# A change to a kernel

A Trainium2 kernel in raw Bass. Each change is traced through the code before it is run; then its result is given, and at the end why.

## The inputs

From the reference program:

~~~python
kernel_name = 'mk_conv_seq_d2_conv_nchw96_d1e003'
~~~

The reference program's inputs, by name, type and shape:

~~~text
x: float32 [16, 96, 64, 64]
L0_conv_fc1_w: float32 [96, 96]
L0_conv_fc1_b: float32 [96]
L0_conv_fc1_s: float32 [96]
L0_conv_fc1_t: float32 [96]
L0_conv_ew: float32 [192, 192]
L0_conv_eb: float32 [192]
L0_conv_es: float32 [192]
L0_conv_et: float32 [192]
L0_conv_fc2_w: float32 [96, 192]
L0_conv_fc2_b: float32 [96]
L0_conv_fc2_s: float32 [96]
L0_conv_fc2_t: float32 [96]
L1_conv_w1: float32 [576, 96]
L1_conv_g1: float32 [576]
L1_conv_b1: float32 [576]
L1_conv_m1: float32 [576]
L1_conv_v1: float32 [576]
L1_conv_wd: float32 [576, 1, 3, 3]
L1_conv_gd: float32 [576]
L1_conv_bd: float32 [576]
L1_conv_md: float32 [576]
L1_conv_vd: float32 [576]
L1_conv_w2: float32 [96, 576]
L1_conv_g2: float32 [96]
L1_conv_b2: float32 [96]
L1_conv_m2: float32 [96]
L1_conv_v2: float32 [96]
~~~

## The kernel

This version passes the check below. Parts that the changes do not touch are left out, as marked.

~~~python
import concourse.bass as bass
from concourse import mybir
from contextlib import ExitStack
B, C, H, W = 16, 96, 64, 64
WS = 8
NODES = WS * WS
O = 2 * C
KN = 8
HID = 576
FULL, HALF = HID // 128, HID % 128
PAIRS = (H // WS) * (W // WS) // 2
CHUNKS = H // WS
PPC = PAIRS // CHUNKS
CW = WS * W
STRIP = 16
STRIPS = H // STRIP
SLOTS = PAIRS // STRIPS
TAPS = 9
PADW = W + 2
ONE128 = 128
NPAIRS, NSTRIPS = B * PAIRS, B * STRIPS
def valid(v, n):
    return not isinstance(v, int) or 0 <= v < n
FC1_AT = {1: 0, 2: 1, 4: 2, 5: 3}
SSQ_AT = {2: 0, 3: 1, 5: 2, 6: 3}
NORMS_AT = 7
DIAG_AT = {8: 0, 10: 1, 11: 2, 12: 3}
INV_AT = {9: 0, 11: 1, 12: 2, 13: 3}
XN_AT = {10: 0, 12: 1, 13: 2, 14: 3}
# ... lines 30 to 35 left out
TAP_COUNTS = [5, 4, 4, 6, 4, 5, 6, 6]
ORDER = ('ssq', 'fc1', 'inv', 'fc2', 'w1', 'w2')
STORE_AT = {o + 1: q for o, q in W2_AT.items() if q % 2 == 1}
FIRST = [(g, k) for k in range(1, TAPS) for g in (0, 1)]
SECOND = [(g, k) for k in range(1, TAPS) for g in (2, 3, 4)]
TAP_AT = {2 + n: (FIRST + SECOND)[sum(TAP_COUNTS[:n]):sum(TAP_COUNTS[:n + 1])]
          for n in range(SLOTS)}
def w1_slot(gr, m):
    return next(o for o, parts in W1_AT.items() if (gr, m) in parts)
def due_in(table, b, p):
    found = []
    for o in sorted(table, reverse=True):
        if (p - o) % SLOTS == 0:
            k = (p - o) // SLOTS - 2
            if valid(STRIPS * b + k, NSTRIPS):
                found.append((o, k % STRIPS, STRIPS * b + k, table[o]))
    return found
def misc_jobs(b, p):
    jobs = []
# ... lines 55 to 73 left out
    jobs.sort(key=lambda job: ORDER.index(job[0]))
    return jobs
PART_STARTS = (0.25, 0.5, 0.75)
def part_of(jobs, part):
    return [k for k in range(len(jobs)) if sum(k >= f * len(jobs) for f in PART_STARTS) == part]
def jobs_in(b, upto=PAIRS):
    return sum(len(misc_jobs(b, p)) for p in range(16 if b < 0 else 0, upto))
PER_IMAGE = jobs_in(1)
BEFORE = {-1: 0, 0: jobs_in(-1)}
# ... lines 83 to 86 left out
def jobs_before(b):
    return BEFORE[b] if isinstance(b, int) else BEFORE[1] + (b - 1) * PER_IMAGE
def job_at(b, p, kind, which):
    n = 0
    for pp in range(16 if isinstance(b, int) and b < 0 else 0, PAIRS):
        for j in misc_jobs(b, pp):
            n += 1
            if pp == p and j[0] == kind and j[-1] == which:
                return jobs_before(b) + n
    raise AssertionError((b, p, kind, which))
def bank_of(b, p, k):
    if not isinstance(b, int):
        b = 1
    return (jobs_before(b) + jobs_in(b, p) + k) % 2
def when(b, p, ago):
    p -= ago
    return (b, p) if p >= 0 else (b - 1, p + PAIRS)
def tap_number(s, g, k):
    k -= 1
    return s * 5 * (TAPS - 1) + (2 * k + g if g < 2 else 2 * (TAPS - 1) + 3 * k + g - 2) + 1
def due(count):
    return not isinstance(count, int) or count > 0
def build(nc, x, p97, p128, rows97, consts, consts128, consts16, out):
    f32, f16, u32 = mybir.dt.float32, mybir.dt.float16, mybir.dt.uint32
    ALU, ACT, AX = mybir.AluOpType, mybir.ActivationFunctionType, mybir.AxisListType
    ctx = ExitStack()
    with ctx:
        def sb(name, shape, dt=f32):
            return ctx.enter_context(nc.sbuf_tensor(name, shape, dt))
        def pb(name, shape):
            return ctx.enter_context(nc.psum_tensor(name, shape, f32))
        def sem(name):
            return ctx.enter_context(nc.semaphore(name))
        w97 = sb("w97", [C + 1, P97])
        w128 = sb("w128", [128, P128])
        cst = sb("cst", [128, CF])
        ones = sb("ones", [C, 1])
        onesq = sb("onesq", [128, 4 * PPC, C + 1])
        eye128 = sb("eye128", [128, 128])
        c16 = sb("c16", [128, C16], f16)
        wVU = sb("wVU", [C + 1, 2, O])
        l0sc = sb("l0sc", [C, 2])
# ... lines 129 to 132 left out
        tmp2 = sb("tmp2", [C, 2])
        zrow = sb("zrow", [128, W])
        expo = sb("expo", [128, 1])
        def col97(k):
            return w97[0:C, k:k + 1]
        fc1T = w97[0:C, 0:C]
        w1T = w97[0:C, C:C + HID]
        V97 = C + HID
        fc2T = w128[:, 0:3 * C].rearrange("p (k c) -> p k c", k=3)
        w2T = w128[:, 3 * C:8 * C].rearrange("p (g c) -> p g c", g=5)
        wd = w128[:, 8 * C:8 * C + 45].rearrange("p (g k) -> p g k", g=5)
        bnp = w128[:, 8 * C + 45:8 * C + 85].rearrange("p (n g) -> p n g", n=8)
        o_ = 8 * C + 85
        fc2s_row, g2_row, v2_row = (w128[:, o_ + k * C:o_ + (k + 1) * C] for k in range(3))
        nbias = cst[:, 0:1]
        maskw = cst[:, 1:17].rearrange("p (win k) -> p win k", win=2)
        eye = cst[:, 81:81 + NODES]
        I2 = c16[:, 0:NODES]
        Imask = c16[:, 64:128]
        negI = c16[:, 192:256]
        LK = c16[0:32, 256:256 + KN * 128].rearrange("p (k m) -> p k m", k=KN)
        xin = sb("xin", [C, 2, 4 * CW])
        xres = sb("xres", [C, 4, CW])
        y = sb("y", [C + 1, CHUNKS, CW])
        xn = sb("xn", [C + 1, 4, CW])
        xs = sb("xs", [C + 1, 4, CW])
        ysq = sb("ysq", [C, 2, CW])
        ssq = sb("ssq", [128, 4 * PPC])
        clamped = sb("clamped", [128, 4 * PPC])
        inv = sb("inv", [128, 4 * PPC])
        sqn = sb("sqn", [128, 4 * PPC])
        diag = sb("diag", [128, 2, PPC, 128])
        invb = sb("invb", [C + 1, 2, CW])
        top8 = sb("top8", [128, 2, 8])
        idx = sb("idx", [128, 2, 8], u32)
        feat = sb("feat", [128, 2, 2, 2 * KN], f16)
        featT = sb("featT", [32, 2, NODES], f16)
        VU = sb("VU", [128, 2, 2, O])
        MV = sb("MV", [128, 2, 2, (KN + 1) * NODES])
        g = sb("g", [128, 2, 3, NODES, KN + 1])
        gflat = g[:, 0].rearrange("p c n k -> p (c n k)")
        c16f = gflat[:, 0:C16]
        r97 = g[0:C + 1, 1].rearrange("p c n k -> p (c n k)")[:, 0:3 * O]
        hid = sb("hid", [128, 2, PPC, 3, NODES])
        x1 = sb("x1", [C, H, W])
        hpad = sb("hpad", [128, 5, STRIP + 2, PADW])
        acc = sb("acc", [128, 2, 5, STRIP * W])
        res = sb("res", [C, 2, CW])
        pmisc = [pb(f"pmisc{k}", [128, 512]) for k in range(2)]
        pscore = pb("pscore", [128, 512])
        pself = pb("pself", [128, 512])
        pone = pb("pone", [128, KN, NODES])
        pvu = pb("pvu", [128, 512])
        pg = [pb(f"pg{k}", [128, 512]) for k in range(2)]
# ... lines 187 to 196 left out
        score_ready, top8_ready, idx_ready, a_ready, feat_ready = (sem(n) for n in (
            "score_ready", "top8_ready", "idx_ready", "a_ready", "feat_ready"))
        featT_ready, featT_evac, onehot_in, onehot_ready = (sem(n) for n in (
            "featT_ready", "featT_evac", "onehot_in", "onehot_ready"))
# ... lines 201 to 206 left out
        def image_loop(eng, image, tail):
            image(-1, 16, PAIRS)
            image(0, 0, PAIRS)
            with eng.Fori(1, B - 1) as b:
                image(b, 0, PAIRS)
            image(B - 1, 0, PAIRS)
            image(B, 0, tail)
        @block.sync
        def _(sp):
            xv = x.rearrange("b c row col -> b c (row col)")
            ov = out.rearrange("b c row col -> b c (row col)")
            def load_half(b, h):
                sp.dma_start(xin[:, h, :], xv[b, :, h * 4 * CW:(h + 1) * 4 * CW]).then_inc(xin_load[h], 16)
            def load_res(b, c):
                sp.dma_start(xres[:, c % 4, :], xv[b, :, c * CW:(c + 1) * CW]).then_inc(xres_load[c % 4], 16)
            sp.dma_start(w97[:, :], p97).then_inc(w97_load, 16)
            load_half(0, 0)
            sp.dma_start(w128[:, :], p128).then_inc(param_load, 16)
            sp.dma_start(r97[:, :], rows97).then_inc(param_load, 16)
            sp.dma_start(cst[:, :], consts).then_inc(param_load, 16)
            sp.dma_start(eye128[:, :], consts128).then_inc(param_load, 16)
            sp.dma_start(c16f[:, :], consts16).then_inc(param_load, 16)
            load_half(0, 1)
            def image(b, p0, p1):
                for p in range(p0, p1):
                    if p in (1, 8) and valid(b, B) and valid(b + 1, B):
                        h = p // 8
                        if due(count := CHUNKS * b + 4 * h + 4):
                            sp.wait_ge(ysq_ready, count)
                        sp.sem_inc(sp_passed, 1)
                        load_half(b + 1, h)
                    if isinstance(b, int) and b == -1 and p >= 28:
                        load_res(0, p - 28)
                    if p % 4 == 2:
                        bc, c = (b, (p - 6) // 4) if p >= 6 else (b - 1, CHUNKS - 1)
                        bl, cl = (bc, c + 4) if c < 4 else (bc + 1, c - 4)
                        if valid(bc, B) and valid(bl, B):
                            fb, fp = when(b, p, 1)
                            sp.wait_ge(misc_evac, job_at(fb, fp, "fc2", c))
                            sp.sem_inc(sp_passed, 1)
                            load_res(bl, cl)
                    for o, t, s, q in due_in(STORE_AT, b, p):
                        fb, fp = when(b, p, 1)
                        sp.wait_ge(misc_evac, job_at(fb, fp, "w2", q))
                        sp.sem_inc(sp_passed, 1)
                        c = 2 * t + q // 2
                        bs = b if p - o >= 2 * SLOTS else b - 1
                        sp.dma_start(ov[bs, :, c * CW:(c + 1) * CW], res[:, q // 2, :]).then_inc(
                            store_done[q // 2], 16)
            image_loop(sp, image, TAIL)
            for k in range(2):
                sp.wait_ge(store_done[k], 16 * NSTRIPS)
        @block.gpsimd
        def _(pool):
            pool.wait_ge(consts_ready, 2)
            def inverse_norms(b, p, bi, h):
                n = 2 * bi + h
                fb, fp = when(b, p, 1)
                if due(count := job_at(fb, fp, "ssq", 4 * h + 3)):
                    pool.wait_ge(misc_evac, count)
                if due(count := 4 * n):
                    pool.wait_ge(diag_ready, count)
                pool.sem_inc(pool_passed, 1)
                nc.gpsimd.tensor_scalar(clamped[:, :], ssq[:, :], 1e-24, None, ALU.max).then_inc(pool_step, 1)
                pool.wait_ge(pool_step, 3 * n + 1)
                nc.gpsimd.tensor_tensor(inv[:, :], clamped[:, :], expo[:, 0:1].to_broadcast([128, 4 * PPC]),
                                        ALU.pow).then_inc(pool_step, 1)
                pool.wait_ge(pool_step, 3 * n + 2)
                nc.gpsimd.tensor_tensor(sqn[:, :], ssq[:, :], inv[:, :], ALU.mult).then_inc(pool_step, 1)
                pool.wait_ge(pool_step, 3 * n + 3)
                if due(count := 4 * n):
                    pool.wait_ge(xn_ready, count)
                pool.sem_inc(pool_passed, 1)
                nc.gpsimd.tensor_scalar(onesq[:, :, C], sqn[:, :], -0.5, None, ALU.mult).then_inc(inv_ready, 1)
            def stationary_copy(bi, c):
                pool.wait_ge(xn_ready, CHUNKS * bi + c + 1)
                if due(count := PPC * (CHUNKS * bi + c - 3)):
                    pool.wait_ge(score_ready, count)
                pool.sem_inc(pool_passed, 1)
                nc.gpsimd.tensor_copy(xs[0:C, c % 4, :], xn[0:C, c % 4, :]).then_inc(xs_ready, 1)
            def image(b, p0, p1):
                for p in range(p0, p1):
                    h = 1 if p < 16 else 0
                    bi = b if h else b + 1
                    if p % 16 == NORMS_AT and valid(bi, B):
                        inverse_norms(b, p, bi, h)
                    if p % 16 in XN_AT and valid(bi, B):
                        stationary_copy(bi, 4 * h + XN_AT[p % 16])
            image_loop(pool, image, TAIL)
        @block.tensor
        def _(pe):
            def shared_job(b, p, k, job):
                n = jobs_before(b) + jobs_in(b if isinstance(b, int) else 1, p) + k
                if due(count := n - 1):
                    pe.wait_ge(misc_evac, count)
                ps = pmisc[bank_of(b, p, k)]
                kind = job[0]
                if kind == "fc1":
                    bi, c = job[1:]
                    if c % 4 == 0:
                        if due(count := 16 * (bi + 1)):
                            pe.wait_ge(xin_load[c // 4], count)
                    last = nc.tensor.matmul(ps[0:C, :], fc1T, xin[:, c // 4, (c % 4) * CW:(c % 4 + 1) * CW],
                                            start=True, stop=True)
                elif kind == "ssq":
                    bi, c = job[1:]
                    if due(count := CHUNKS * bi + c + 1):
                        pe.wait_ge(ysq_ready, count)
                    for j in range(PPC):
                        last = nc.tensor.matmul(ps[:, j:j + 1], ysq[:, c % 2, j * 128:(j + 1) * 128], ones[:, :],
                                                start=True, stop=True)
                elif kind == "inv":
                    bi, c = job[1:]
                    if due(count := CHUNKS * bi + c + 1):
                        pe.wait_ge(diag_ready, count)
                    for j in range(PPC):
                        last = nc.tensor.matmul(ps[0:C + 1, j * 128:(j + 1) * 128], onesq[:, (c % 4) * PPC + j, :],
                                                diag[:, c % 2, j, :], start=True, stop=True)
                elif kind == "fc2":
                    bc, c = job[1:]
                    if due(count := PAIRS * bc + PPC * (c + 1)):
                        pe.wait_ge(hid_ready, count)
                    hc = hid[:, c % 2]
                    pw = ps[0:C, :].rearrange("p (q win n) -> p q win n", q=PPC, win=2)
# ... lines 331 to 333 left out
                    nc.tensor.matmul(ps[0:C, :].rearrange("p (q n) -> p q n", q=PPC), fc2T[:, 0, :],
                                     hc[:, :, 0:2, :].rearrange("p q win n -> p q (win n)"), start=False, stop=False)
                    pe.wait_ge(xres_load[c % 4], 16 * (2 * bc + c // 4 + 1))
                    last = nc.tensor.matmul(ps[0:C, :].rearrange("p (win row col) -> p win row col", win=WS, row=WS),
                                            eye128[0:C, 0:C],
                                            xres[:, c % 4, :].rearrange("p (row win col) -> p win row col", row=WS,
                                                                        win=WS), start=False, stop=True)
                elif kind == "w1":
                    t, s, (gr, m) = job[1:]
                    if gr == 0 and m == 0:
                        c = min(2 * t + 2, CHUNKS - 1)
                        fb, fp = when(b, p, w1_slot(0, 0) + (3 if c % 2 == 0 else 7))
                        pe.wait_ge(misc_evac, job_at(fb, fp, "fc2", c))
                    top = STRIP * t - 1
                    if gr < FULL:
                        r0, r1 = 6 * m, 6 * m + 6
                        lo, hi = max(top + r0, 0), min(top + r1, H)
                        o = (lo - top - r0) * W
                        last = nc.tensor.matmul(ps[:, o:o + (hi - lo) * W], w1T[:, gr * 128:(gr + 1) * 128],
                                                x1[:, lo:hi, :], start=True, stop=True)
                    else:
                        for u in range(2):
                            first = top + 8 * u + 5 * m
                            lo, hi = max(first, 0), min(first + 5, H)
                            o = (lo - first) * W
                            last = nc.tensor.matmul(ps[64 * u:64 * u + 64, o:o + (hi - lo) * W],
                                                    w1T[:, FULL * 128:HID], x1[:, lo:hi, :], start=True, stop=True)
                else:
                    t, s, q = job[1:]
                    par = t % 2
                    if q == 0:
                        if due(count := 5 * (s + 1)):
                            pe.wait_ge(relu_done, count)
                    for gr in range(FULL):
                        nc.tensor.matmul(ps[0:C, 0:4 * W], w2T[:, gr, :], acc[:, par, gr, q * 4 * W:(q + 1) * 4 * W],
                                         start=(gr == 0), stop=False)
                    u = 64 * (q // 2)
                    nc.tensor.matmul(ps[0:C, 0:4 * W], w2T[u:u + 64, FULL, :],
                                     acc[u:u + 64, par, FULL, (q % 2) * 4 * W:(q % 2 + 1) * 4 * W],
                                     start=False, stop=False)
                    row = STRIP * t + 4 * q
                    last = nc.tensor.matmul(ps[0:C, 0:4 * W], eye128[0:C, 0:C], x1[:, row:row + 4, :],
                                            start=False, stop=True)
                last.then_inc(misc_ready, 1)
            def pair(p):
                p %= PAIRS
                return p // PPC, (p % PPC) * 128
            def scores(b, P, p):
                c, o = pair(p)
                if o == 0:
                    if due(count := CHUNKS * b + p // PPC + 1):
                        pe.wait_ge(xs_ready, count)
                if due(count := P):
                    pe.wait_ge(idx_ready, count)
                S = pscore[:, 0:NODES]
                for w in range(2):
                    at = slice(o + 64 * w, o + 64 * w + 64)
                    nc.tensor.matmul(S[64 * w:64 * w + 64, :], xs[:, c % 4, at], xn[:, c % 4, at], start=True, stop=False)
                for w in range(2):
                    last = nc.tensor.matmul(S[64 * w:64 * w + 64, :], Imask, negI, start=False, stop=True)
                last.then_inc(score_ready, 1)
            def feature_transpose(P, p):
                if due(count := P + 1):
                    pe.wait_ge(feat_ready, count)
                if due(count := P - 2):
                    pe.wait_ge(self_gelu, count)
                if due(count := P):
                    pe.wait_ge(featT_evac, count)
                nc.tensor.matmul(pself[0:32, 256:320], feat[:, p % 2].rearrange("p f n -> p (f n)"), I2,
                                 start=True, stop=True).then_inc(featT_ready, 1)
            def expand(P, p):
                if due(count := P + 1):
                    pe.wait_ge(featT_evac, count)
                if due(count := P):
                    pe.wait_ge(onehot_ready, count)
                for k in range(KN):
                    last = nc.tensor.matmul(pone[:, k, :], LK[:, k, :], featT[:, p % 2, :], start=True, stop=True)
                last.then_inc(onehot_in, 1)
            def values(P, p):
                c, o = pair(p)
                if due(count := P):
                    pe.wait_ge(vu_evac, count)
                for w in range(2):
                    nodes = y[:, c, o + NODES * w:o + NODES * (w + 1)]
                    for k in range(2):
                        h = 64 * (w ^ k)
                        last = nc.tensor.matmul(pvu[h:h + 64, O * w:O * (w + 1)], nodes, wVU[:, k, :], start=True,
                                                stop=True)
                last.then_inc(vu_ready, 1)
            def gather(P, p, part):
                n = 3 * P + part
                if due(count := n - 1):
                    pe.wait_ge(gelu_done, count)
                ps = pg[(3 * p + part) % 2]
                r = p % 2
                cols = [MV[:, r, w, 0:KN * NODES] for w in range(2)]
                if part < 2:
                    last = nc.tensor.matmul(ps[:, :], VU[:, r, part, 0:ONE128], cols[part], start=True, stop=True)
                else:
                    for w in range(2):
                        last = nc.tensor.matmul(ps[64 * w:64 * w + 64, :], VU[:, r, w, ONE128:O], cols[w],
                                                start=True, stop=True)
                last.then_inc(gather_ready, 1)
            def gather_self(P, p):
                r = p % 2
                pe.wait_ge(featT_evac, P + 3 if not isinstance(P, int) else min(P + 3, NPAIRS))
                for w in range(2):
                    nc.tensor.matmul(pself[:, 64 * w:64 * w + 64], VU[:, r, w, 0:ONE128], MV[:, r, w, KN * NODES:],
                                     start=True, stop=True)
                for w in range(2):
                    last = nc.tensor.matmul(pself[64 * w:64 * w + 64, 128:192], VU[:, r, w, ONE128:O],
                                            MV[:, r, w, KN * NODES:], start=True, stop=True)
                last.then_inc(self_ready, 1)
            pe.wait_ge(consts_ready, 1)
            def image(b, p0, p1):
                for p in range(p0, p1):
                    P = PAIRS * b + p
                    if isinstance(b, int) and b == -1 and p == 16 + NORMS_AT:
                        pe.wait_ge(consts_ready, 2)
                    jobs = misc_jobs(b, p)
                    if valid(P + 3, NPAIRS):
                        scores(b, P + 3, p + 3)
                    if valid(P, NPAIRS):
                        if due(count := P + 1):
                            pe.wait_ge(onehot_ready, count)
                        if due(count := P + 1):
                            pe.wait_ge(vu_evac, count)
                        gather(P, p, 0)
                    for k in part_of(jobs, 0):
                        shared_job(b, p, k, jobs[k])
                    if valid(P + 1, NPAIRS):
                        expand(P + 1, p + 1)
                    if valid(P + 2, NPAIRS):
                        feature_transpose(P + 2, p + 2)
                    if valid(P, NPAIRS):
                        gather(P, p, 1)
                    for k in part_of(jobs, 1):
                        shared_job(b, p, k, jobs[k])
                    if valid(P + 1, NPAIRS):
                        values(P + 1, p + 1)
                    if valid(P, NPAIRS):
                        gather(P, p, 2)
                    for k in part_of(jobs, 2):
                        shared_job(b, p, k, jobs[k])
                    if valid(P, NPAIRS):
                        gather_self(P, p)
                    for k in part_of(jobs, 3):
                        shared_job(b, p, k, jobs[k])
            image_loop(pe, image, TAIL)
        @block.scalar
        def _(act):
            def shared_evac(b, p, k, job):
                n = jobs_before(b) + jobs_in(b if isinstance(b, int) else 1, p) + k
                ps = pmisc[bank_of(b, p, k)]
                kind = job[0]
                act.wait_ge(misc_ready, n + 1)
                if kind == "fc1":
# ... lines 491 to 493 left out
                    if due(count := CHUNKS * (bi - 1) + c + 1):
                        act.wait_ge(xn_ready, count)
                    src = ps[0:C, :].rearrange("p (row win col) -> p row win col", row=WS, win=WS)
                    dst = y[0:C, c, :].rearrange("p (win row col) -> p row win col", win=WS, row=WS)
                    nc.scalar.activation(dst, src, ACT.Identity, bias=l0sc[:, 0:1],
                                         scale=col97(V97 + 1)).then_inc(misc_evac, 1)
                    act.wait_ge(misc_evac, n + 1)
                    nc.scalar.activation(ysq[:, c % 2, :], y[0:C, c, :], ACT.Square).then_inc(ysq_ready, 1)
                elif kind == "ssq":
                    bi, c = job[1:]
# ... lines 504 to 506 left out
                    nc.scalar.activation(ssq[:, (c % 4) * PPC:(c % 4 + 1) * PPC], ps[:, 0:PPC],
                                         ACT.Copy).then_inc(misc_evac, 1)
                elif kind == "inv":
                    bi, c = job[1:]
                    if due(count := CHUNKS * bi + c - 1):
                        act.wait_ge(xn_ready, count)
                    nc.scalar.activation(invb[:, c % 2, :], ps[0:C + 1, :], ACT.Copy).then_inc(misc_evac, 1)
                elif kind == "fc2":
                    bc, c = job[1:]
# ... lines 516 to 518 left out
                elif kind == "w1":
# ... lines 520 to 536 left out
                    else:
# ... lines 538 to 542 left out
                        else:
# ... lines 544 to 546 left out
                            for u in range(2):
# ... lines 548 to 552 left out
                                last = nc.scalar.activation(
                                    hpad[h:h + 64, gr, r0:r1, 1:W + 1],
                                    ps[h:h + 64, o:o + (r1 - r0) * W].rearrange("p (row col) -> p row col", col=W),
                                    ACT.Relu, bias=sh[h:h + 64, :], scale=sc[h:h + 64, :])
                            last.then_inc(misc_evac, 1)
                else:
                    t, s, q = job[1:]
                    cc = q // 2
                    if q % 2 == 0:
                        if due(count := 16 * s):
                            act.wait_ge(store_done[cc], count)
                    nc.scalar.activation(res[:, cc, (q % 2) * 4 * W:(q % 2 + 1) * 4 * W], ps[0:C, 0:4 * W],
                                         ACT.Identity, bias=sc2[:, 1:2]).then_inc(misc_evac, 1)
            def featT_copy(P, p):
                act.wait_ge(featT_ready, P + 1)
                if due(count := P - 1):
                    act.wait_ge(onehot_in, count)
                nc.scalar.activation(featT[:, p % 2, :], pself[0:32, 256:320], ACT.Copy).then_inc(featT_evac, 1)
            def feature_square(P, p):
                act.wait_ge(a_ready, P + 1)
                nc.scalar.activation(feat[:, p % 2, 1, :], feat[:, p % 2, 0, :], ACT.Square).then_inc(feat_ready, 1)
            def onehot(P, p):
                act.wait_ge(onehot_in, P + 1)
                if due(count := P - 1):
                    act.wait_ge(self_ready, count)
                for w in range(2):
                    h = 64 * w
                    last = nc.scalar.activation(MV[h:h + 64, p % 2, w, 0:KN * NODES].rearrange("p (n k) -> p n k", k=KN),
                                                pone[h:h + 64, :, :].rearrange("p k n -> p n k"), ACT.Relu,
                                                bias=nbias[h:h + 64, :], scale=1.0)
                last.then_inc(onehot_ready, 1)
            def vu_copy(P, p):
                act.wait_ge(vu_ready, P + 1)
                r = p % 2
                nc.scalar.activation(VU[:, r, :, :], pvu[:, 0:2 * O].rearrange("p (win o) -> p win o", win=2),
                                     ACT.Copy).then_inc(vu_evac, 1)
            def gelu(P, p, part):
                act.wait_ge(gather_ready, 3 * P + part + 1)
                if part == 0:
                    if due(count := P - 1):
                        act.wait_ge(hid_ready, count)
                nc.scalar.activation(g[:, p % 2, part, :, 0:KN],
                                     pg[(3 * p + part) % 2][:, :].rearrange("p (n k) -> p n k", k=KN),
                                     ACT.Gelu).then_inc(gelu_done, 1)
            def gelu_self(P, p):
                act.wait_ge(self_ready, P + 1)
                nc.scalar.activation(g[:, p % 2, :, :, KN],
                                     pself[:, 0:192].rearrange("p (c n) -> p c n", c=3),
                                     ACT.Gelu).then_inc(self_gelu, 1)
            def tap0(b, p, o, t, gr):
                m = 2 if gr < FULL else 1
                fb, fp = when(b, p, o - w1_slot(gr, m))
                act.wait_ge(misc_evac, job_at(fb, fp, "w1", (gr, m)))
                rows = STRIP if gr < FULL else STRIP // 2
                nc.scalar.activation(acc[:, t % 2, gr, 0:rows * W].rearrange("p (row col) -> p row col", col=W),
                                     hpad[:, gr, 0:rows, 0:W], ACT.Copy, scale=wd[:, gr, 0:1]).then_inc(tap0_done, 1)
            def relu2(s, par, gr):
                if due(count := tap_number(s, gr, TAPS - 1)):
                    act.wait_ge(tap_done, count)
                n = STRIP * W if gr < FULL else STRIP * W // 2
                nc.scalar.activation(acc[:, par, gr, 0:n], acc[:, par, gr, 0:n], ACT.Relu,
                                     bias=shd[:, gr:gr + 1], scale=scd[:, gr:gr + 1]).then_inc(relu_done, 1)
            def diagonals(bi, c):
                act.wait_ge(inv_ready, 2 * bi + c // 4 + 1)
                for j in range(PPC):
                    k = (c % 4) * PPC + j
                    last = nc.scalar.activation(diag[:, c % 2, j, :], eye128[:, :], ACT.Copy, scale=inv[:, k:k + 1])
                last.then_inc(diag_ready, 1)
# ... lines 621 to 625 left out
            def image(b, p0, p1):
                for p in range(p0, p1):
                    P = PAIRS * b + p
                    if isinstance(b, int) and b == -1 and p == 16 + NORMS_AT:
                        act.wait_ge(consts_ready, 2)
                    jobs = misc_jobs(b, p)
                    h = 1 if p < 16 else 0
                    bi = b if h else b + 1
                    if valid(P, NPAIRS):
                        gelu(P, p, 0)
                    for k in part_of(jobs, 0):
                        shared_evac(b, p, k, jobs[k])
                    for o, t, s, groups in due_in(TAP0_AT, b, p):
                        for gr in groups:
                            tap0(b, p, o, t, gr)
                    if valid(P + 1, NPAIRS):
                        onehot(P + 1, p + 1)
                    if valid(P + 2, NPAIRS):
                        featT_copy(P + 2, p + 2)
                    if valid(P, NPAIRS):
                        gelu(P, p, 1)
                    for k in part_of(jobs, 1):
                        shared_evac(b, p, k, jobs[k])
                    if p % 16 in DIAG_AT and valid(bi, B):
                        diagonals(bi, 4 * h + DIAG_AT[p % 16])
                    if valid(P + 1, NPAIRS):
                        vu_copy(P + 1, p + 1)
                    if valid(P, NPAIRS):
                        gelu(P, p, 2)
                    if valid(P + 3, NPAIRS):
                        feature_square(P + 3, p + 3)
                    for k in part_of(jobs, 2):
                        shared_evac(b, p, k, jobs[k])
                    if valid(P, NPAIRS):
                        gelu_self(P, p)
                    for k in part_of(jobs, 3):
                        shared_evac(b, p, k, jobs[k])
                    for o, t, s, groups in due_in(TAP0_LATE, b, p):
                        for gr in groups:
                            tap0(b, p, o, t, gr)
                    for _, t, s, groups in due_in(RELU2_AT, b, p):
                        for gr in groups:
                            relu2(s, t % 2, gr)
            image_loop(act, image, TAIL)
        @block.vector
        def _(dve):
            steps = [0]
            def step(ins):
                steps[0] += 1
                ins.then_inc(dve_setup, 1)
                dve.wait_ge(dve_setup, steps[0])
            nc.vector.memset(ones[:, :], 1.0)
            nc.vector.memset(y[C:C + 1, :, :], 1.0)
            nc.vector.memset(xs[C:C + 1, :, :], 1.0)
            dve.wait_ge(w97_load, 16)
            for k, v in ((0, V97), (1, V97 + 3)):
                step(nc.vector.tensor_tensor(l0sc[:, k:k + 1], col97(v), col97(v + 1), ALU.mult))
                step(nc.vector.tensor_tensor(l0sc[:, k:k + 1], l0sc[:, k:k + 1], col97(v + 2), ALU.add))
            dve.sem_inc(consts_ready, 1)
            nc.vector.memset(hpad[:, :, :, 0:1], 0.0)
            nc.vector.memset(hpad[:, :, :, W + 1:PADW], 0.0)
            nc.vector.memset(zrow[:, :], 0.0)
            nc.vector.memset(expo[:, :], -0.5)
            nc.vector.memset(onesq[:, :, :], 1.0)
            dve.wait_ge(param_load, 80)
            EPS = 1e-5
            nc.vector.tensor_scalar(bn[:, 0, :], bnp[:, 3, :], EPS, None, ALU.add).then_inc(bn_sqrt_in, 1)
            nc.vector.tensor_scalar(bn[:, 1, :], bnp[:, 7, :], EPS, None, ALU.add).then_inc(bn_sqrt_in, 1)
            nc.vector.tensor_scalar(tmp2[:, 0:1], col97(V97 + 9), EPS, None, ALU.add).then_inc(bn_sqrt_in, 1)
            nc.vector.tensor_scalar(v2_row, v2_row, EPS, None, ALU.add).then_inc(bn_sqrt_in, 1)
            step(nc.vector.tensor_copy(c16[:, :], c16f[:, :]))
            for r in range(2):
                for w in range(2):
                    v, u = 64 * w, 64 * (1 - w)
                    nc.vector.tensor_copy(MV[v:v + 64, r, w, KN * NODES:], eye[v:v + 64, :])
                    nc.vector.tensor_copy(MV[u:u + 64, r, w, KN * NODES:], eye[u:u + 64, :])
                    step(nc.vector.tensor_copy(MV[u:u + 64, r, w, 0:KN * NODES].rearrange("p (n k) -> p n k", k=KN),
                                               eye[u:u + 64, :].unsqueeze(2).to_broadcast([64, NODES, KN])))
            es = r97[:, 0:O]
            step(nc.vector.tensor_tensor(wVU[:, 1, :], r97[:, O:2 * O], r97[:, 2 * O:3 * O], ALU.subtract))
            step(nc.vector.tensor_tensor(wVU[:, 1, :], wVU[:, 1, :], es, ALU.mult))
            step(nc.vector.tensor_tensor(wVU[:, 0, :], r97[:, 2 * O:3 * O], es, ALU.mult))
            step(nc.vector.tensor_tensor(wVU[C:C + 1, 1, :], wVU[C:C + 1, 1, :],
                                         w97[C:C + 1, 0:O], ALU.add))
            dve.wait_ge(bn_sqrt_out, 3)
            step(nc.vector.reciprocal(bn[:, 0:2, :], bn[:, 0:2, :]))
            step(nc.vector.reciprocal(tmp2[:, 0:1], tmp2[:, 0:1]))
            for k, (sc, sh) in enumerate(((sc1, sh1), (scd, shd))):
                step(nc.vector.tensor_tensor(sc[:, :], bnp[:, 4 * k, :], bn[:, k, :], ALU.mult))
                step(nc.vector.tensor_tensor(sh[:, :], bnp[:, 4 * k + 2, :], sc[:, :], ALU.mult))
                step(nc.vector.tensor_tensor(sh[:, :], bnp[:, 4 * k + 1, :], sh[:, :], ALU.subtract))
            step(nc.vector.reciprocal(v2_row, v2_row))
            step(nc.vector.tensor_tensor(g2_row, g2_row, v2_row, ALU.mult))
            step(nc.vector.tensor_tensor(fc2T, fc2T, fc2s_row.unsqueeze(1).to_broadcast([128, 3, C]), ALU.mult))
            step(nc.vector.tensor_tensor(w2T, w2T, g2_row.unsqueeze(1).to_broadcast([128, 5, C]), ALU.mult))
            step(nc.vector.tensor_tensor(sc2[:, 0:1], col97(V97 + 6), tmp2[:, 0:1], ALU.mult))
            step(nc.vector.tensor_tensor(sc2[:, 1:2], col97(V97 + 8), sc2[:, 0:1], ALU.mult))
            nc.vector.tensor_tensor(sc2[:, 1:2], col97(V97 + 7), sc2[:, 1:2], ALU.subtract).then_inc(consts_ready, 1)
            def largest(P, p):
                if due(count := P + 1):
                    dve.wait_ge(score_ready, count)
                dve.sem_inc(dve_passed, 1)
                nc.vector.max(top8[:, p % 2, :], pscore[:, 0:NODES]).then_inc(top8_ready, 1)
            def indices(P, p):
                r = p % 2
                if due(count := P + 1):
                    dve.wait_ge(top8_ready, count)
                dve.sem_inc(dve_passed, 1)
                nc.vector.max_index(idx[:, r, :], top8[:, r, :], pscore[:, 0:NODES]).then_inc(idx_ready, 1)
            def feature_a(P, p):
                r = p % 2
                if due(count := P + 1):
                    dve.wait_ge(idx_ready, count)
                if due(count := P - 1):
                    dve.wait_ge(featT_ready, count)
                nc.vector.scalar_tensor_tensor(out=feat[:, r, 0, :].rearrange("p (win k) -> p win k", win=2),
                                               in0=idx[:, r, :].unsqueeze(1).to_broadcast([128, 2, KN]),
                                               scalar=-32.0, in1=maskw, op0=ALU.add, op1=ALU.mult).then_inc(a_ready, 1)
            def normalise(b, p, bi, c):
                fb, fp = when(b, p, 1)
                if due(count := job_at(fb, fp, "inv", c)):
                    dve.wait_ge(misc_evac, count)
                if due(count := PPC * (CHUNKS * bi + c - 3)):
                    dve.wait_ge(score_ready, count)
                if due(count := CHUNKS * bi + c - 3):
                    dve.wait_ge(xs_ready, count)
                nc.vector.tensor_tensor(xn[:, c % 4, :], y[:, c, :], invb[:, c % 2, :], ALU.mult).then_inc(xn_ready, 1)
            def maxima(P, p):
                c, j, r = (p % PAIRS) // PPC, p % PPC, p % 2
                if due(count := P + 1):
                    dve.wait_ge(self_gelu, count)
                nc.vector.tensor_reduce(hid[:, c % 2, j, :, :], g[:, r], op=ALU.max, axis=AX.X).then_inc(hid_ready, 1)
            def tap(s, sp_, gr, k):
                dy, dx = k // 3, k % 3
                n = STRIP if gr < FULL else STRIP // 2
                src = hpad[:, gr, dy:dy + n, dx:dx + W]
                dst = acc[:, sp_, gr, 0:n * W].rearrange("p (row col) -> p row col", col=W)
                wk = wd[:, gr, k:k + 1]
                if k == 1:
                    dve.wait_ge(tap0_done, 5 * s + gr + 1)
                else:
                    dve.wait_ge(tap_done, tap_number(s, gr, k - 1))
                nc.vector.scalar_tensor_tensor(out=dst, in0=src, scalar=wk, in1=dst, op0=ALU.mult,
                                               op1=ALU.add).then_inc(tap_done, 1)
            def image(b, p0, p1):
                for p in range(p0, p1):
                    P = PAIRS * b + p
# ... lines 773 to 778 left out
                    if new:
                        largest(P + 3, p + 3)
                    if p % 16 in XN_AT and valid(bi, B):
                        normalise(b, p, bi, 4 * h + XN_AT[p % 16])
                    for a in taps[2:3]:
# ... lines 784 to 788 left out
                    if new:
                        feature_a(P + 3, p + 3)
                    if valid(P - 1, NPAIRS):
                        maxima(P - 1, p - 1)
                    for a in taps[4:]:
                        tap(*a)
            image_loop(dve, image, TAIL)
TAIL = SLOTS + max(STORE_AT) + 1
P97 = C + HID + 12
P128 = 11 * C + 45 + 40
CF = 81 + NODES
C16 = 256 + KN * 128
def kernel(**inputs):
    import numpy as np
    import concourse.bacc as bacc
    from concourse.bass_utils import run_bass_kernel_spmd as run
    f = {k: np.ascontiguousarray(v) for k, v in inputs.items()}
    def l0(n):
        return f["L0_conv_" + n]
    def l1(n):
        return f["L1_conv_" + n]
    def grouped(v):
        v = v.reshape(HID, -1)
        full = v[:FULL * 128].reshape(FULL, 128, -1).transpose(1, 0, 2)
        half = np.concatenate([v[FULL * 128:]] * 2, 0)[:, None, :]
        return np.concatenate([full, half], 1)
    p97 = np.zeros((C + 1, P97), np.float32)
    p97[:C, :C] = l0("fc1_w").T
    p97[:C, C:C + HID] = l1("w1").T
    p97[C, :O] = l0("et")
    names = [l0("fc1_b"), l0("fc1_s"), l0("fc1_t"), l0("fc2_b"), l0("fc2_s"), l0("fc2_t"),
             l1("g2"), l1("b2"), l1("m2"), l1("v2")]
    for k, v in enumerate(names):
        p97[:C, C + HID + k] = v
    fc2T = l0("fc2_w").T
    zeros = np.zeros((O - ONE128, C), np.float32)
    p128 = np.concatenate([
        fc2T[:ONE128], np.concatenate([fc2T[ONE128:], zeros], 0), np.concatenate([zeros, fc2T[ONE128:]], 0),
        grouped(l1("w2").T).reshape(128, -1), grouped(l1("wd")).reshape(128, -1),
    ] + [grouped(l1(n)).reshape(128, 5) for n in ("g1", "b1", "m1", "v1", "gd", "bd", "md", "vd")]
        + [np.broadcast_to(v, (128, C)) for v in (l0("fc2_s"), l1("g2"), l1("v2"))], 1)
    ewT = l0("ew").T
    rows97 = np.zeros((C + 1, 3 * O), np.float32)
    rows97[:, :O] = l0("es")
    rows97[:C, O:2 * O] = ewT[:C]
    rows97[C, O:2 * O] = l0("eb")
    rows97[:C, 2 * O:] = ewT[C:]
    j = np.arange(128) % NODES - 32
    eye = np.eye(NODES, dtype=np.float32)
    cst = np.zeros((128, CF), np.float32)
    cst[:, 0] = 1 - j * j
    cst[:64, 1:9] = 1
    cst[64:, 9:17] = 1
    cst[:, 17:81] = 1
    cst[:, 81:] = np.concatenate([eye, eye], 0)
    c16 = np.zeros((128, C16), np.float32)
    c16[:, 0:64] = np.concatenate([eye, eye], 0)
    c16[:64, 64:192] = np.concatenate([eye, eye], 1)
    c16[:64, 192:256] = -8 * eye
    lk = np.zeros((2, 2, KN, KN, 2, NODES), np.float32)
    for w in range(2):
# ... lines 850 to 856 left out
    args = [nc.dram_tensor(f"in_{n}_dram", a.shape, mybir.dt.from_np(a.dtype), kind="ExternalInput").ap()
            for n, a in arrays.items()]
    out = nc.dram_tensor("out_0_dram", f["x"].shape, mybir.dt.float32, kind="ExternalOutput").ap()
# ... lines 860 to 863 left out
~~~

## The check

Each version is built for the chip and then run in the instruction-level simulator with its race detector on. The run must end, and the outputs must be finite and agree with the reference within bounds. A version can fail by a data race, a semaphore race, a deadlock, NaN or inf, wrong values, a read of memory that it has not written, or a refusal by the build. The simulator fills memory that was never written with NaN and refuses most reads of bytes that still belong to an earlier tile.

## Change 1, to the kernel above

~~~diff
--- before.py
+++ after.py
@@ -139,10 +139,10 @@
         w1T = w97[0:C, C:C + HID]
         V97 = C + HID
         fc2T = w128[:, 0:3 * C].rearrange("p (k c) -> p k c", k=3)
-        w2T = w128[:, 3 * C:8 * C].rearrange("p (g c) -> p g c", g=5)
-        wd = w128[:, 8 * C:8 * C + 45].rearrange("p (g k) -> p g k", g=5)
-        bnp = w128[:, 8 * C + 45:8 * C + 85].rearrange("p (n g) -> p n g", n=8)
-        o_ = 8 * C + 85
+        w2T = w128[:, 3 * C:9 * C].rearrange("p (g c) -> p g c", g=6)
+        wd = w128[:, 9 * C:9 * C + 45].rearrange("p (g k) -> p g k", g=5)
+        bnp = w128[:, 9 * C + 45:9 * C + 85].rearrange("p (n g) -> p n g", n=8)
+        o_ = 9 * C + 85
         fc2s_row, g2_row, v2_row = (w128[:, o_ + k * C:o_ + (k + 1) * C] for k in range(3))
         nbias = cst[:, 0:1]
         maskw = cst[:, 1:17].rearrange("p (win k) -> p win k", win=2)
@@ -150,7 +150,7 @@
         I2 = c16[:, 0:NODES]
         Imask = c16[:, 64:128]
         negI = c16[:, 192:256]
-        LK = c16[0:32, 256:256 + KN * 128].rearrange("p (k m) -> p k m", k=KN)
+        LK = c16[:, 256:256 + KN * 128].rearrange("p (k m) -> p k m", k=KN)
         xin = sb("xin", [C, 2, 4 * CW])
         xres = sb("xres", [C, 4, CW])
         y = sb("y", [C + 1, CHUNKS, CW])
@@ -165,8 +165,8 @@
         invb = sb("invb", [C + 1, 2, CW])
         top8 = sb("top8", [128, 2, 8])
         idx = sb("idx", [128, 2, 8], u32)
-        feat = sb("feat", [128, 2, 2, 2 * KN], f16)
-        featT = sb("featT", [32, 2, NODES], f16)
+        feat = sb("feat", [128, 2, 128], f16)
+        featT = sb("featT", [128, 2, NODES], f16)
         VU = sb("VU", [128, 2, 2, O])
         MV = sb("MV", [128, 2, 2, (KN + 1) * NODES])
         g = sb("g", [128, 2, 3, NODES, KN + 1])
@@ -367,9 +367,8 @@
                     for gr in range(FULL):
                         nc.tensor.matmul(ps[0:C, 0:4 * W], w2T[:, gr, :], acc[:, par, gr, q * 4 * W:(q + 1) * 4 * W],
                                          start=(gr == 0), stop=False)
-                    u = 64 * (q // 2)
-                    nc.tensor.matmul(ps[0:C, 0:4 * W], w2T[u:u + 64, FULL, :],
-                                     acc[u:u + 64, par, FULL, (q % 2) * 4 * W:(q % 2 + 1) * 4 * W],
+                    nc.tensor.matmul(ps[0:C, 0:4 * W], w2T[:, FULL + q // 2, :],
+                                     acc[:, par, FULL, (q % 2) * 4 * W:(q % 2 + 1) * 4 * W],
                                      start=False, stop=False)
                     row = STRIP * t + 4 * q
                     last = nc.tensor.matmul(ps[0:C, 0:4 * W], eye128[0:C, 0:C], x1[:, row:row + 4, :],
@@ -399,7 +398,7 @@
                     pe.wait_ge(self_gelu, count)
                 if due(count := P):
                     pe.wait_ge(featT_evac, count)
-                nc.tensor.matmul(pself[0:32, 256:320], feat[:, p % 2].rearrange("p f n -> p (f n)"), I2,
+                nc.tensor.matmul(pself[:, 256:320], feat[:, p % 2, :], I2,
                                  start=True, stop=True).then_inc(featT_ready, 1)
             def expand(P, p):
                 if due(count := P + 1):
@@ -434,12 +433,14 @@
                         last = nc.tensor.matmul(ps[64 * w:64 * w + 64, :], VU[:, r, w, ONE128:O], cols[w],
                                                 start=True, stop=True)
                 last.then_inc(gather_ready, 1)
-            def gather_self(P, p):
+            def self_full(P, p):
                 r = p % 2
                 pe.wait_ge(featT_evac, P + 3 if not isinstance(P, int) else min(P + 3, NPAIRS))
                 for w in range(2):
                     nc.tensor.matmul(pself[:, 64 * w:64 * w + 64], VU[:, r, w, 0:ONE128], MV[:, r, w, KN * NODES:],
                                      start=True, stop=True)
+            def self_half(P, p):
+                r = p % 2
                 for w in range(2):
                     last = nc.tensor.matmul(pself[64 * w:64 * w + 64, 128:192], VU[:, r, w, ONE128:O],
                                             MV[:, r, w, KN * NODES:], start=True, stop=True)
@@ -469,16 +470,16 @@
                         gather(P, p, 1)
                     for k in part_of(jobs, 1):
                         shared_job(b, p, k, jobs[k])
+                    for k in part_of(jobs, 2) + part_of(jobs, 3):
+                        shared_job(b, p, k, jobs[k])
+                    if valid(P, NPAIRS):
+                        self_full(P, p)
                     if valid(P + 1, NPAIRS):
                         values(P + 1, p + 1)
                     if valid(P, NPAIRS):
                         gather(P, p, 2)
-                    for k in part_of(jobs, 2):
-                        shared_job(b, p, k, jobs[k])
                     if valid(P, NPAIRS):
-                        gather_self(P, p)
-                    for k in part_of(jobs, 3):
-                        shared_job(b, p, k, jobs[k])
+                        self_half(P, p)
             image_loop(pe, image, TAIL)
         @block.scalar
         def _(act):
@@ -567,10 +568,10 @@
                 act.wait_ge(featT_ready, P + 1)
                 if due(count := P - 1):
                     act.wait_ge(onehot_in, count)
-                nc.scalar.activation(featT[:, p % 2, :], pself[0:32, 256:320], ACT.Copy).then_inc(featT_evac, 1)
+                nc.scalar.activation(featT[:, p % 2, :], pself[:, 256:320], ACT.Copy).then_inc(featT_evac, 1)
             def feature_square(P, p):
                 act.wait_ge(a_ready, P + 1)
-                nc.scalar.activation(feat[:, p % 2, 1, :], feat[:, p % 2, 0, :], ACT.Square).then_inc(feat_ready, 1)
+                nc.scalar.activation(feat[:, p % 2, 2 * KN:4 * KN], feat[:, p % 2, 0:2 * KN], ACT.Square).then_inc(feat_ready, 1)
             def onehot(P, p):
                 act.wait_ge(onehot_in, P + 1)
                 if due(count := P - 1):
@@ -648,18 +649,15 @@
                         shared_evac(b, p, k, jobs[k])
                     if p % 16 in DIAG_AT and valid(bi, B):
                         diagonals(bi, 4 * h + DIAG_AT[p % 16])
+                    for k in part_of(jobs, 2) + part_of(jobs, 3):
+                        shared_evac(b, p, k, jobs[k])
                     if valid(P + 1, NPAIRS):
                         vu_copy(P + 1, p + 1)
+                    if valid(P + 3, NPAIRS):
+                        feature_square(P + 3, p + 3)
                     if valid(P, NPAIRS):
                         gelu(P, p, 2)
-                    if valid(P + 3, NPAIRS):
-                        feature_square(P + 3, p + 3)
-                    for k in part_of(jobs, 2):
-                        shared_evac(b, p, k, jobs[k])
-                    if valid(P, NPAIRS):
                         gelu_self(P, p)
-                    for k in part_of(jobs, 3):
-                        shared_evac(b, p, k, jobs[k])
                     for o, t, s, groups in due_in(TAP0_LATE, b, p):
                         for gr in groups:
                             tap0(b, p, o, t, gr)
@@ -685,6 +683,7 @@
             nc.vector.memset(hpad[:, :, :, 0:1], 0.0)
             nc.vector.memset(hpad[:, :, :, W + 1:PADW], 0.0)
             nc.vector.memset(zrow[:, :], 0.0)
+            nc.vector.memset(feat[:, :, :], 0.0)
             nc.vector.memset(expo[:, :], -0.5)
             nc.vector.memset(onesq[:, :, :], 1.0)
             dve.wait_ge(param_load, 80)
@@ -717,7 +716,7 @@
             step(nc.vector.reciprocal(v2_row, v2_row))
             step(nc.vector.tensor_tensor(g2_row, g2_row, v2_row, ALU.mult))
             step(nc.vector.tensor_tensor(fc2T, fc2T, fc2s_row.unsqueeze(1).to_broadcast([128, 3, C]), ALU.mult))
-            step(nc.vector.tensor_tensor(w2T, w2T, g2_row.unsqueeze(1).to_broadcast([128, 5, C]), ALU.mult))
+            step(nc.vector.tensor_tensor(w2T, w2T, g2_row.unsqueeze(1).to_broadcast([128, 6, C]), ALU.mult))
             step(nc.vector.tensor_tensor(sc2[:, 0:1], col97(V97 + 6), tmp2[:, 0:1], ALU.mult))
             step(nc.vector.tensor_tensor(sc2[:, 1:2], col97(V97 + 8), sc2[:, 0:1], ALU.mult))
             nc.vector.tensor_tensor(sc2[:, 1:2], col97(V97 + 7), sc2[:, 1:2], ALU.subtract).then_inc(consts_ready, 1)
@@ -738,7 +737,7 @@
                     dve.wait_ge(idx_ready, count)
                 if due(count := P - 1):
                     dve.wait_ge(featT_ready, count)
-                nc.vector.scalar_tensor_tensor(out=feat[:, r, 0, :].rearrange("p (win k) -> p win k", win=2),
+                nc.vector.scalar_tensor_tensor(out=feat[:, r, 0:2 * KN].rearrange("p (win k) -> p win k", win=2),
                                                in0=idx[:, r, :].unsqueeze(1).to_broadcast([128, 2, KN]),
                                                scalar=-32.0, in1=maskw, op0=ALU.add, op1=ALU.mult).then_inc(a_ready, 1)
             def normalise(b, p, bi, c):
@@ -795,7 +794,7 @@
             image_loop(dve, image, TAIL)
 TAIL = SLOTS + max(STORE_AT) + 1
 P97 = C + HID + 12
-P128 = 11 * C + 45 + 40
+P128 = 12 * C + 45 + 40
 CF = 81 + NODES
 C16 = 256 + KN * 128
 def kernel(**inputs):
@@ -822,9 +821,12 @@
         p97[:C, C + HID + k] = v
     fc2T = l0("fc2_w").T
     zeros = np.zeros((O - ONE128, C), np.float32)
+    w2T = np.ascontiguousarray(l1("w2").T)
+    w2G = [w2T[k * 128:(k + 1) * 128] for k in range(FULL)]
+    w2G += [np.concatenate([w2T[FULL * 128:], zeros], 0), np.concatenate([zeros, w2T[FULL * 128:]], 0)]
     p128 = np.concatenate([
         fc2T[:ONE128], np.concatenate([fc2T[ONE128:], zeros], 0), np.concatenate([zeros, fc2T[ONE128:]], 0),
-        grouped(l1("w2").T).reshape(128, -1), grouped(l1("wd")).reshape(128, -1),
+        np.concatenate(w2G, 1), grouped(l1("wd")).reshape(128, -1),
     ] + [grouped(l1(n)).reshape(128, 5) for n in ("g1", "b1", "m1", "v1", "gd", "bd", "md", "vd")]
         + [np.broadcast_to(v, (128, C)) for v in (l0("fc2_s"), l1("g2"), l1("v2"))], 1)
     ewT = l0("ew").T
~~~

### Trace

1. The diff in order.
   - w128 views: w2T goes from 5 to 6 groups of C; wd, bnp and the row views shift by C.
   - LK takes 128 partitions of c16. feat becomes [128,2,128] f16 and featT [128,2,64].
   - w2 job: the half-group matmul takes 128 rows of w2T and acc.
   - feature_transpose writes pself[:,256:320] on 128 partitions.
   - gather_self is split into self_full (waits featT_evac) and self_half (raises self_ready).
   - PE slot order: job parts 2 and 3 move up, then self_full, values, gather part 2, self_half.
   - ACT: featT_copy and feature_square get the new shapes. Parts 2 and 3 move before vu_copy, and feature_square goes before gelu part 2.
   - DVE: memset of feat, g2 broadcast over 6, feature_a slice 0:16.
   - Host: P128 = 12C+85, and w2G replaces grouped(w2.T).

2. Does the packing agree? Host columns: fc2 3C, w2G 4C+2C, wd 45, eight bn groups of 5 = 40, three rows 3C, so 12C+85 = 1237. Views: w2T 3C:9C, wd 9C:9C+45, bnp to 9C+85, rows to 12C+85. They agree. Group 4 holds `w2T[512:576]` above 64 zero rows and group 5 the reverse, so `FULL + q // 2` picks upper rows for q=0,1 and lower for q=2,3, as the old `u` did. acc group 4 is written on all 128 partitions over 512 columns by tap0, taps and relu2, and `relu_done` 5*(s+1) precedes q=0. The zero weights meet finite data.

3. Is every byte of the wider feature operands written? `nc.vector.memset(feat[:, :, :], 0.0)` fills 128 columns. feature_a rewrites 0:16 and feature_square 16:32. The memset precedes feature_a on the same queue with many completed `step` waits between, and feat_ready carries it to PE through a_ready. pself rows 32–127 come out 0, so featT rows 32–127 are 0. LK rows 32–127 come from c16, which starts as `np.zeros`; host lines 850–856 are left out, but finite values there meet zeros. Closed.

4. Space, per partition. Setup: w97 2736, w128 4948, cst 580, onesq 6208, eye128 512, c16 2560, wVU 1536, small items 280. Then xin 16384, xres 8192, y 16384, xn and xs 16384, ysq 4096, ssq to sqn 256, diag 4096, invb 4096, top8 and idx 128, feat 512, featT 256, VU 3072, MV 9216, g 13824, hid 6144, x1 16384, hpad 23760, acc 40960, res 4096. The sum is 207600 bytes; the batch-norm tensors in left-out lines add a few hundred. The Trainium skill's SBUF page gives about 208 KiB usable, 212992, so it fits.

5. Does the new order make a cycle? ACT's parts 2 and 3 follow gelu part 1, and PE issues these jobs after gather part 1. vu_copy(P+1) follows values(P+1), which needs only vu_copy(P). feature_square(P+3) needs feature_a(P+3), which hangs on scores(P+3) at the slot's head and on older taps, not on gelu part 2. gather part 2 waits gelu_done 3P+1, raised by gelu(P,0). fc2 for chunk c sits at slot 4c+5 and needs maxima(4c+3), run in DVE slot 4c+4. No cycle shows.

6. MV and VU: onehot(P+1) waits self_ready ≥ P, raised by self_half(P-1), the last PE item of the slot before; MATMULs complete in program order. vu_copy(P+1) follows vu_ready P+2, behind self_half(P-1). Both hold.

7. pself has one bank. Does anything order gelu_self(P-1), which reads `pself[:, 0:192]`, before self_full(P), which writes columns 0:128? In a middle slot, P=100: feature_transpose(102) waits self_gelu ≥ 100, raised by gelu_self(99), and precedes self_full(100) on PE. Closed there. Its own featT reader is closed by featT_evac ≥ 103.

8. Last trips: NPAIRS = 512. At P=510 (b=15, p=30) `valid(P + 2, NPAIRS)` is false, so there is no transpose and no self_gelu wait; likewise P=511. In the old order gather(P,2) preceded gather_self and waited gelu_done ≥ 3P+1, i.e. gelu(P,0), which follows gelu_self(P-1) on ACT. Now self_full precedes gather(P,2).

9. What remains before self_full(511)?
   - gather(511,0): onehot_ready 512 and vu_evac 512, both raised in ACT slot 510 before gelu_self(510); gelu_done 1532, gelu(510,1).
   - gather(511,1): gelu_done 1533, gelu(510,2), just before gelu_self(510).
   - self_full: featT_evac ≥ min(514,512) = 512, raised in slot 509.
   None covers gelu_self(510). The two could meet in one bank and quadrant, and PE also overwrites bytes being read.

10. Could shared jobs close it? Job n waits misc_evac ≥ n-1, so a slot's third job would wait for its own slot's first evacuation, after gelu(P,0). Slots 30 and 31 have no fc1, ssq, inv or fc2 job for a valid target (fc2 sits at p%4 = 1). The w1 and w2 tables are left out. TAP_AT bounds them: offset 5 holds the last three FIRST taps and the first SECOND taps of groups 2, 3 and 4, so the w1 pieces for those groups are due by offset 5. W2_AT gives one q per offset, and the last taps fall at offset 9, so w2 follows that. With non-negative w1 offsets, residues 6 and 7 hold no w1 job and at most one w2 job each. One job waits only for evacuations of earlier slots, before gelu_self. At slot 31 the gap then stays open; negative table offsets would be needed for three jobs there.

11. Ranking: packing, zero fill, space, order and buffers hold. The tail write of self_full(511), and probably self_full(510), against gelu_self of the preceding pair has lost its ordering wait. The race detector should meet it at the end of the last image. The left-out job tables are the one thing that could still cover it. The forecast is a data race on pself.

Verdict before the run: it fails with a data race (chance of passing: 30 in 100).

### Result

The version failed with a data race.

~~~text
PsumBankConflict: PSUM bank conflict (core 0): PE WRITE(pself) and the earlier Activation READ(pself) both use PSUM bank 3, partitions 0-31, and nothing orders them: the earlier instruction is Activation instruction #7671 and engine PE is only synchronized with Activation instructions through #7670.
Prior Instruction I-9688 : ACT Activation wait:S[self_ready]>=511 out=[dt.float32@g_set+8:[[3456, 128], [9, 192]]] in=[dt.float32@pself_set:[[512, 128], [1, 192]], 0, 1, 0] func=ActivationFunctionType.Gelu  update:S[self_gelu]++1
Current Instruction I-5874 :  PE Matmult wait:S[featT_evac]>=512 out=[dt.float32@pself_set:[[512, 128], [1, 64]]] in=[dt.float32@MV_set+1664:[[2304, 128], [1, 64]], dt.float32@VU_set+384:[[768, 128], [1, 128]]] start_tensor_calc=True stop_tensor_calc=True tile_size=(128, 128) tile_position=(0, 0) 
~~~

## Trying a fix

Step 9 found this. Activation #7671, waiting `self_ready` ≥ 511, is `gelu_self(510)`; the PE write with `VU_set+384` is `self_full(511)`, whose waits reach only #7670. `self_full(P)` must itself wait for `self_gelu` ≥ P, which covers every tail slot.

~~~diff
--- before.py
+++ after.py
@@ -436,4 +436,6 @@
             def self_full(P, p):
                 r = p % 2
+                if due(count := P):
+                    pe.wait_ge(self_gelu, count)
                 pe.wait_ge(featT_evac, P + 3 if not isinstance(P, int) else min(P + 3, NPAIRS))
                 for w in range(2):
~~~

`gelu_self(P-1)` raises `self_gelu` to P, so its read of `pself` ends before either `self_full` write, at P=510 and 511 too. It needs only `self_half(P-1)` and earlier work, so no cycle arises. The next increment comes after `self_half(P)`, hence after this wait. In middle slots the transpose already waits for the same count. The remaining risk is a second fault that this one hid in the left-out lines, which seems small. Chance of passing: 88 in 100.

The patched version passed the check.

The run confirms that `self_full(511)` is now ordered after the reader and that the wait brings no deadlock; it does not test pair 510 alone, and the patched version was not run on a chip. The patch cures the fault. At P=511 it gives up the overlap of `self_full(P)` with `gelu_self(P-1)`, which was the race itself. Placing `self_full` after `gather(P, p, 2)` again would also order them, but takes back part of the new order.

## Why change 1 failed

The rule comes from the message and the Trainium skill's PSUM page: two engines in one bank and quadrant must be ordered. That page reports such overlap as a hardware error with wrong reads, and PE also overwrites unread columns, so a chip is exposed too; not run. Before the change, `gather(P, p, 2)` ran first on PE, and its `gelu_done` wait reached `gelu(P, 0)`, which ACT runs after `gelu_self(P-1)`.

The trace in hindsight. The forecast was right, by the real cause. Steps 8 and 9 decided it, and both hold. Step 10's "One job waits only for evacuations of earlier slots" is too strong: a w2 job with q = 0 also waits `relu_done`, which ACT raises in `relu2`, after `gelu_self` in its slot. If a job did order 510, either it was such a q = 0 job or that step's count of the jobs at residue 6 is wrong. Step 11's "probably self_full(510)" is not borne out: the message names 511 first, so 510 was likely ordered by a job in the unprinted tables. Step 10 rested on left-out `W1_AT` and `W2_AT` and an assumption of non-negative offsets; the result settles that no job covers 511. The patched version waits at both pairs, so a fault at 510 would be gone too.

To carry over. When a write is moved ahead of an instruction whose wait also protected its buffer, check the last trips, where a guard such as `valid(P + 2, NPAIRS)` drops the other wait that covers the middle ones.
